# A change to a kernel

A Trainium2 kernel in raw Bass. Each change is traced through the code before it is run; then its result is given, and at the end why.

## The reference

~~~python
import numpy as np
import jax
import jax.numpy as jnp
def _softmax(x, axis=-1):
    return jax.nn.softmax(x, axis=axis)
def _gelu(x):
    return jax.nn.gelu(x, approximate=True)
def _silu(x):
    return jax.nn.silu(x)
def _sigmoid(x):
    return jax.nn.sigmoid(x)
def _layernorm(x, axis=-1, eps=1e-05):
    m = jnp.mean(x, axis=axis, keepdims=True)
    v = jnp.var(x, axis=axis, keepdims=True)
    return (x - m) / jnp.sqrt(v + eps)
def _scatter_add(tgt, idx, src, axis=0):
    return tgt.at[idx].add(src)
def _segment_sum(src, seg, n):
    return jax.ops.segment_sum(src, seg, n)
kernel_name = 'mk_adj_resnorm_d2_adj_r2_86e014'
def setup_inputs(seed: int=0):
    np.random.seed(seed)
    _w = jnp.asarray
    def _rec_inputs():
        import jax
        import jax.numpy as jnp
        _gk = jax.random.key(seed)
        x = -0.0002928 + 1 * jax.random.normal(jax.random.fold_in(_gk, 1), (16, 512, 256), jnp.float32)
        _a = jax.random.bernoulli(jax.random.fold_in(_gk, 2), 0.00390625, (16, 512, 512))
        _a = jnp.logical_or(_a, jnp.swapaxes(_a, -1, -2))
        _a = jnp.logical_or(_a, jnp.eye(512, dtype=bool))
        adj = _a.astype(jnp.int32)
        return (x, adj)
    x, adj = _rec_inputs()
    def _L0_gnn_setup():
        import jax, jax.numpy as jnp
        import numpy as np
        L = 3
        D = 256
        B, N = (8, 512)
        EPS = 1e-05
        def layernorm(x, gamma, beta):
            mu = jnp.mean(x, axis=-1, keepdims=True)
            var = jnp.var(x, axis=-1, keepdims=True)
            return (x - mu) * jax.lax.rsqrt(var + EPS) * gamma + beta
        key = jax.random.key(seed)
        ks = jax.random.split(key, 12)
        s = 1.0 / np.sqrt(D)
        node_features = jax.random.normal(ks[0], (B, N, D), dtype=jnp.float32)
        adjacency_matrix = jax.random.randint(ks[1], (B, N, N), 0, 2, dtype=jnp.int32)
        return {'node_features': node_features, 'adjacency_matrix': adjacency_matrix, 'attn_w': jax.random.normal(ks[2], (L, 2 * D), dtype=jnp.float32) * (1.0 / np.sqrt(2 * D)), 'attn_b': jax.random.normal(ks[3], (L,), dtype=jnp.float32) * 0.01, 'W1': jax.random.normal(ks[4], (L, D, 4 * D), dtype=jnp.float32) * s, 'b1': jnp.zeros((L, 4 * D), dtype=jnp.float32), 'W2': jax.random.normal(ks[5], (L, 4 * D, D), dtype=jnp.float32) * (1.0 / np.sqrt(4 * D)), 'b2': jnp.zeros((L, D), dtype=jnp.float32), 'g1': jnp.ones((L, D), dtype=jnp.float32), 'beta1': jnp.zeros((L, D), dtype=jnp.float32), 'g2': jnp.ones((L, D), dtype=jnp.float32), 'beta2': jnp.zeros((L, D), dtype=jnp.float32)}
    _L0_gnn_all = _L0_gnn_setup()
    _L0_gnn_in = {k: v for k, v in _L0_gnn_all.items() if k in ('attn_w', 'attn_b', 'W1', 'b1', 'W2', 'b2', 'g1', 'beta1', 'g2', 'beta2')}
    del _L0_gnn_all
    def _L1_gnn_setup():
        import jax, jax.numpy as jnp
        import numpy as np
        ALPHA = 0.2
        K_NUM = 16
        NEG_INF = -9000000000000000.0
        key = jax.random.key(seed)
        k1, k2, k3, k4 = jax.random.split(key, 4)
        B, N, F_in, F_out = (4, 1024, 256, 256)
        h = jax.random.normal(k1, (B, N, F_in), dtype=jnp.float32)
        adj = jax.random.randint(k2, (B, N, N), 0, 2, dtype=jnp.int32)
        def xavier(k, shape, gain=1.414):
            fan_in, fan_out = (shape[0], shape[1])
            bound = gain * np.sqrt(6.0 / (fan_in + fan_out))
            return jax.random.uniform(k, shape, jnp.float32, -bound, bound)
        W = xavier(k3, (F_in, F_out))
        a = xavier(k4, (2 * F_out, 1))
        return {'h': h, 'adj': adj, 'W': W, 'a': a}
    _L1_gnn_all = _L1_gnn_setup()
    _L1_gnn_in = {k: v for k, v in _L1_gnn_all.items() if k in ('W', 'a')}
    del _L1_gnn_all
    return {'x': x, 'adj': adj, 'L0_gnn_attn_w': _L0_gnn_in['attn_w'], 'L0_gnn_attn_b': _L0_gnn_in['attn_b'], 'L0_gnn_W1': _L0_gnn_in['W1'], 'L0_gnn_b1': _L0_gnn_in['b1'], 'L0_gnn_W2': _L0_gnn_in['W2'], 'L0_gnn_b2': _L0_gnn_in['b2'], 'L0_gnn_g1': _L0_gnn_in['g1'], 'L0_gnn_beta1': _L0_gnn_in['beta1'], 'L0_gnn_g2': _L0_gnn_in['g2'], 'L0_gnn_beta2': _L0_gnn_in['beta2'], 'L1_gnn_W': _L1_gnn_in['W'], 'L1_gnn_a': _L1_gnn_in['a']}
def reference(x, adj, L0_gnn_attn_w, L0_gnn_attn_b, L0_gnn_W1, L0_gnn_b1, L0_gnn_W2, L0_gnn_b2, L0_gnn_g1, L0_gnn_beta1, L0_gnn_g2, L0_gnn_beta2, L1_gnn_W, L1_gnn_a):
    import jax
    import jax.numpy as jnp
    def _L0_gnn_ref(node_features, adjacency_matrix, attn_w, attn_b, W1, b1, W2, b2, g1, beta1, g2, beta2):
        import jax, jax.numpy as jnp
        import numpy as np
        L = 3
        D = 256
        B, N = (8, 512)
        EPS = 1e-05
        def layernorm(x, gamma, beta):
            mu = jnp.mean(x, axis=-1, keepdims=True)
            var = jnp.var(x, axis=-1, keepdims=True)
            return (x - mu) * jax.lax.rsqrt(var + EPS) * gamma + beta
        n = adjacency_matrix.shape[-1]
        mask = adjacency_matrix.astype(jnp.float32) + jnp.eye(n, dtype=jnp.float32) > 0
        x = node_features
        d = x.shape[-1]
        for l in range(attn_w.shape[0]):
            si = x @ attn_w[l, :d]
            sj = x @ attn_w[l, d:]
            scores = si[:, :, None] + sj[:, None, :] + attn_b[l]
            scores = jnp.where(scores >= 0, scores, 0.2 * scores)
            scores = jnp.where(mask, scores, -jnp.inf)
            attn = jax.nn.softmax(scores, axis=-1)
            agg = jnp.einsum('bij,bjd->bid', attn, x)
            h = layernorm(x + agg, g1[l], beta1[l])
            ff = jax.nn.gelu(h @ W1[l] + b1[l], approximate=False) @ W2[l] + b2[l]
            x = layernorm(h + ff, g2[l], beta2[l])
        return x
    def _L1_gnn_ref(h, adj, W, a):
        import jax, jax.numpy as jnp
        import numpy as np
        ALPHA = 0.2
        K_NUM = 16
        NEG_INF = -9000000000000000.0
        F_out = W.shape[1]
        Wh = jnp.einsum('bnf,fo->bno', h, W)
        a1, a2 = (a[:F_out, 0], a[F_out:, 0])
        e_src = Wh @ a1
        e_dst = Wh @ a2
        e = e_src[:, :, None] + e_dst[:, None, :]
        e = jnp.where(e > 0, e, ALPHA * e)
        e = jnp.where(adj > 0, e, NEG_INF)
        attention = jax.nn.softmax(e, axis=2)
        topk_vals = jax.lax.top_k(attention, K_NUM)[0]
        kth = topk_vals[:, :, -1:]
        attention = jnp.where(attention < kth, 0.0, attention)
        h_prime = jnp.einsum('bij,bjo->bio', attention, Wh)
        return jax.nn.elu(h_prime)
    x = _layernorm(x + _L0_gnn_ref(x, adj, L0_gnn_attn_w, L0_gnn_attn_b, L0_gnn_W1, L0_gnn_b1, L0_gnn_W2, L0_gnn_b2, L0_gnn_g1, L0_gnn_beta1, L0_gnn_g2, L0_gnn_beta2), axis=-1)
    x = _layernorm(x + _L1_gnn_ref(x, adj, L1_gnn_W, L1_gnn_a), axis=-1)
    return x
_drawn_inputs = setup_inputs
def setup_inputs(seed=0):
    import zlib
    import numpy as np
    out = dict(_drawn_inputs(seed))
    spreads = {'L0_gnn_b1': (0.0, 0.1),
     'L0_gnn_b2': (0.0, 0.1),
     'L0_gnn_g1': (1.0, 0.2),
     'L0_gnn_beta1': (0.0, 0.1),
     'L0_gnn_g2': (1.0, 0.2),
     'L0_gnn_beta2': (0.0, 0.1)}
    factors = {'L0_gnn_attn_b': 64.0}
    for name, (base, spread) in spreads.items():
        noise = np.random.default_rng([zlib.crc32(name.encode()), seed]).standard_normal(out[name].shape)
        drawn = base * np.exp(spread * noise) if base else spread * noise
        out[name] = jnp.asarray(drawn.astype(out[name].dtype))
    for name, factor in factors.items():
        out[name] = (out[name] * factor).astype(out[name].dtype)
    return out
~~~

## The kernel

This version passes the check below. Parts that the changes do not touch are left out, as marked.

~~~python
import concourse.bass as bass
from concourse import mybir
from contextlib import ExitStack
B, N, D, F = 16, 512, 256, 1024
FFN_LAYERS = 3
LAST = FFN_LAYERS
LAYERS = FFN_LAYERS + 1
P = 128
NT = N // P
DT = D // P
FT = F // P
EPS = 1e-5
SLOPE = 0.2
MASKED = 9e15
TOP = 16
STREAMS = LAYERS
ORDER = (2, 1, 0, 3)
ROUNDS = B + LAYERS - 1
SLOTS = ROUNDS * LAYERS
HIDDEN = 3
BODY = STREAMS * LAYERS
FIRST_STEP = -3
LOOP_FIRST = (LAYERS - 1) * LAYERS + 2
LOOP_COUNT = (SLOTS - LAYERS * (LAYERS - 1) - 2 - LOOP_FIRST) // BODY
def slot(j):
    if not 0 <= j < SLOTS:
        return None
    layer = ORDER[j % LAYERS]
    b = j // LAYERS - layer
    return (layer, b) if 0 <= b < B else None
def is_ffn(j):
    return slot(j) is not None and slot(j)[0] < FFN_LAYERS
def is_last(j):
    return slot(j) is not None and slot(j)[0] == LAST
def is_skip(j):
    return slot(j) is not None and slot(j)[0] == FFN_LAYERS - 1
def is_first(j):
    return slot(j) is not None and slot(j)[0] == 0
def is_any(j):
    return slot(j) is not None
def before(kind, j):
    return sum(1 for m in range(max(0, min(j, SLOTS))) if kind(m))
def hidden(k, f):
    return (FT * before(is_ffn, k) + f) % HIDDEN
def scores_at(k):
    return 4 if is_last(k + 1) else 6
class Step:
    def __init__(self, k, turn=None):
        self.k, self.turn = k, turn
    def count(self, kind, j, per, extra=0):
        c = per * before(kind, j) + extra
        if self.turn is None:
            return c
        return self.turn * (per * (before(kind, LOOP_FIRST + BODY) - before(kind, LOOP_FIRST))) + c
    def batch(self, j):
        b = slot(j)[1]
        return b if self.turn is None else self.turn * STREAMS + b
def run_steps(engine, step):
    for k in range(FIRST_STEP, LOOP_FIRST):
        step(Step(k))
    with engine.Fori(0, LOOP_COUNT) as turn:
        for k in range(LOOP_FIRST, LOOP_FIRST + BODY):
            step(Step(k, turn))
    for k in range(LOOP_FIRST + LOOP_COUNT * BODY, SLOTS + 1):
        step(Step(k))
def gnn_kernel(nc, x, adj, attn_w, attn_b, W1, b1, W2, b2, g1, beta1, g2, beta2, W, a, out):
    f32, f32r, bf16, i32 = (mybir.dt.float32, mybir.dt.float32r, mybir.dt.bfloat16, mybir.dt.int32)
    ALU = mybir.AluOpType
    ACT = mybir.ActivationFunctionType
# ... lines 70 to 73 left out
    with ctx:
        def sb(name, shape, dt=f32):
            return ctx.enter_context(nc.sbuf_tensor(name, shape, dt))
        def bank(name):
            return ctx.enter_context(nc.psum_tensor(name, [P, 512], f32))
        def sem(name):
            return ctx.enter_context(nc.semaphore(name))
# ... lines 81 to 88 left out
        g1_b = sb("g1_b", [P, FFN_LAYERS, D])
        beta1_b = sb("beta1_b", [P, FFN_LAYERS, D])
        g2_b = sb("g2_b", [P, FFN_LAYERS, D])
        beta2_b = sb("beta2_b", [P, FFN_LAYERS, D])
# ... lines 93 to 97 left out
        feat = [sb(f"feat{q}", [P, NT, D]) for q in range(STREAMS)]
        mask = [sb(f"mask{q}", [P, NT, N], bf16) for q in range(STREAMS)]
        wh = sb("wh", [P, NT, D])
        prob = [sb(f"prob{i}", [P, NT, N]) for i in range(2)]
        small = sb("small", [P, N])
        hid = [sb(f"hid{i}", [P, NT, D]) for i in range(2)]
# ... lines 104 to 115 left out
        stats = {n: sb(f"stats_{n}", [P, NT, 6]) for n in ("att", "fin", "ffn", "skip")}
        mom = {n: sb(f"mom_{n}", [P, NT, 2]) for n in ("att", "fin", "ffn", "skip")}
        veps = {n: sb(f"veps_{n}", [P, NT]) for n in ("att", "fin", "ffn", "skip")}
        rstd = {n: sb(f"rstd_{n}", [P, NT]) for n in ("att", "fin", "ffn", "skip")}
        tb = [bank(f"tb{i}") for i in range(2)]
# ... lines 121 to 142 left out
        xT_out = sem("xT_out")
# ... lines 144 to 151 left out
        xT_copied = sem("xT_copied")
        wh_copied = sem("wh_copied")
        elu_exp = sem("elu_exp")
# ... lines 155 to 159 left out
        elu_in = sem("elu_in")
        ab_read = sem("ab_read")
        last_ab_read = sem("last_ab_read")
        att_var = sem("att_var")
# ... lines 164 to 169 left out
        ffn_norm = sem("ffn_norm")
# ... lines 171 to 179 left out
        skip_rstd = sem("skip_rstd")
        def stream(j):
            return slot(j)[1] % STREAMS
        chunks = []
# ... lines 184 to 192 left out
        def staged(c):
            return hid[c % 2][:, :, :].rearrange("p t d -> p (t d)")
# ... lines 195 to 201 left out
        N_CONSTS = 10
        block = ctx.enter_context(nc.Block())
        @block.sync
        def _(sp):
            for n, (dst, src) in enumerate(load_views()):
                if n:
                    src = src.partition_broadcast(P)
                sp.dma_start(dst, src).then_inc(consts_loaded, 16)
            with nc.allow_non_contiguous_dma(reason="one small load of a bias, turned"):
                sp.dma_start(b1_col[:, :], b1.rearrange("l (f p) -> p (l f)", p=P)).then_inc(consts_loaded, 16)
            for c, (src, hi, lo) in enumerate(chunks):
                if c >= 2:
                    sp.wait_ge(weights_lo, c - 1)
                dst = staged(c)
                if len(src.shape) == 3:
                    dst = dst.rearrange("p (f n) -> p f n", n=D)
                sp.dma_start(dst, src).then_inc(weights_in[c % 2], 16)
            def step(s):
                k = s.k
                j = k + 3
                if is_first(j):
                    if is_last(k):
                        sp.wait_ge(fin_sum, s.count(is_last, k + 1, 1))
                    elif before(is_first, j):
                        sp.wait_ge(dots_done, s.count(is_any, j - 3, 1))
                    sp.dma_start(feat[stream(j)][:, :, :], x_v[s.batch(j)]).then_inc(x_loaded, 16)
                if is_last(k - 1):
                    sp.wait_ge(fin_norm, s.count(is_last, k, 1))
                    sp.dma_start(out_v[s.batch(k - 1)], wh[:, :, :]).then_inc(stored, 16)
            run_steps(sp, step)
            sp.wait_ge(stored, 16 * B)
        @block.gpsimd
        def _(pool):
# ... lines 235 to 241 left out
            pool.wait_ge(consts_loaded, 16 * N_CONSTS)
            def power(kind):
                return g.tensor_tensor(rstd[kind][:, :], veps[kind][:, :], minus_half[:, :], ALU.pow)
            def may_wait():
                g.tensor_tensor(waited[:, :], minus_half[:, :], minus_half[:, :], ALU.mult)
                pool.drain()
            def load_adjacency(s, j):
                if is_first(j):
                    if before(is_any, j - 2):
                        pool.wait_ge(masked_done, s.count(is_any, j - 2, NT))
                        may_wait()
                    g.dma_start(mask[stream(j)][:, :, :], adj_v[s.batch(j)]).then_inc(adj_loaded, 16)
                if is_last(j):
                    pool.wait_ge(masked_done, s.count(is_any, j - 6, NT))
                    may_wait()
                    for t in range(NT):
# ... lines 258 to 277 left out
            def score_sum(s, j, t):
                pool.wait_ge(relu_done, s.count(is_any, j, NT, t + 1))
                p = prob[j % 2][:, t, :]
                g.tensor_tensor(p, p, small[:, :], ALU.add).then_inc(score_made, 1)
            def step(s):
                k = s.k
                if is_ffn(k):
                    l = slot(k)[0]
                    pool.wait_ge(hT_out, s.count(is_ffn, k + 1, DT))
                    h = hid[k % 2][:, :, :]
                    bias = b2_b[:, l:l + 1, :].to_broadcast([P, NT, D])
                    g.tensor_tensor(h, h, bias, ALU.add).then_inc(plus_b2, 1)
                if is_skip(k - 2):
                    pool.wait_ge(skip_var, s.count(is_skip, k - 1, 1))
                    power("skip").then_inc(skip_rstd, 1)
                if is_ffn(k - 1):
                    pool.wait_ge(ffn_var, s.count(is_ffn, k, 1))
                    power("ffn").then_inc(ffn_rstd, 1)
                load_adjacency(s, k + 4)
                if is_skip(k - 1):
                    pool.wait_ge(ffn_norm, s.count(is_ffn, k, 1))
                    may_wait()
                    g.dma_start(feat[stream(k - 1)][:, :, :], x_v[s.batch(k - 1)], accum_op=ALU.add)\
                     .then_inc(skip_added, 16)
                for t in range(NT):
                    masks(s, k + 2, t)
                if is_ffn(k + 1):
                    pool.wait_ge(att_var, s.count(is_ffn, k + 2, 1))
                    power("att").then_inc(att_rstd, 1)
                if is_last(k - 1):
                    pool.wait_ge(fin_var, s.count(is_last, k, 1))
                    power("fin").then_inc(fin_rstd, 1)
                if is_any(k + 2):
                    for t in range(NT):
                        score_sum(s, k + 2, t)
            run_steps(pool, step)
        @block.scalar
        def _(act):
            ac = nc.scalar
            for c, (src, hi, lo) in enumerate(chunks):
                act.wait_ge(weights_in[c % 2], 16 * (c // 2 + 1))
                ac.activation(hi, staged(c), ACT.Copy).then_inc(weights_hi, 1)
            act.wait_ge(consts_loaded, 16 * N_CONSTS)
            def exponentials(s, j, t):
                act.wait_ge(masked_done, s.count(is_any, j, NT, t + 1))
                p = prob[j % 2][:, t, :]
                ac.activation(p, p, ACT.Exp, bias=low[:, j % 2, t:t + 1], scale=-1.0,
                              accum_out=den[:, j % 2, t:t + 1]).then_inc(exp_done, 1)
            def copy_pT(s, j, t):
                if is_last(j):
                    turned, copied, kind, bank = last_pT_out, last_pT_copied, is_last, tb[1]
                else:
                    turned, copied, kind, bank = pT_out, pT_copied, is_ffn, tb[t % 2]
                act.wait_ge(turned, s.count(kind, j, NT, t + 1))
                ac.activation(prob[j % 2][:, t, :], bank[:, :], ACT.Copy).then_inc(copied, 1)
            def source_scores(s, j, t):
                if t == 0:
                    act.wait_ge(sj_out, s.count(is_any, j + 1, 1))
                    if before(is_any, j):
                        act.wait_ge(score_made, s.count(is_any, j, NT))
                    ac.activation(small[:, :], sj[:, :], ACT.Copy, scale=SLOPE).then_inc(small_done, 1)
                    act.wait_ge(small_done, s.count(is_any, j + 1, 1))
                    if is_last(j - 2):
                        act.wait_ge(last_agg_out, s.count(is_last, j - 1, NT))
                ac.activation(prob[j % 2][:, t, :], small[:, :], ACT.Relu, bias=source[:, j % 2, t:t + 1],
                              scale=(1.0 - SLOPE) / SLOPE).then_inc(relu_done, 1)
            def step(s):
                k = s.k
                for f in range(FT):
                    if is_ffn(k):
                        l = slot(k)[0]
                        act.wait_ge(up_out, s.count(is_ffn, k, FT, f + 1))
                        if f >= HIDDEN or before(is_ffn, k):
                            act.wait_ge(down_out, s.count(is_ffn, k, FT, f + 1 - HIDDEN))
                        if f >= 2 or before(is_ffn, k):
                            act.wait_ge(gl_done, s.count(is_ffn, k, FT, f - 1))
                        b, i = b1_col[:, l * FT + f:l * FT + f + 1], hidden(k, f)
                        ac.activation(gh[:, i, :], fb[f % 2][:, :], ACT.Gelu, bias=b)
                        ac.activation(gf[:, f % 2, :], fb[f % 2][:, :], ACT.Gelu, bias=b).then_inc(gelu_done, 1)
                    if is_any(k + 1) and f == 1 and not is_last(k):
                        for t in range(NT):
                            exponentials(s, k + 1, t)
                    if is_last(k - 1) and f == 1:
                        act.wait_ge(elu_in, s.count(is_last, k, 1))
                        ac.activation(wh[:, :, :], wh[:, :, :], ACT.Exp).then_inc(elu_exp, 1)
                    j = k + 2
                    if f == 1 and is_last(j):
                        if before(is_last, j):
                            act.wait_ge(stored, s.count(is_last, j, 16))
                        for h in range(2):
                            act.wait_ge(wh_out, s.count(is_last, j, 2, h + 1))
                            rows = wh[:, 2 * h:2 * h + 2, :].rearrange("p t d -> p (t d)")
                            ac.activation(rows, ab[h][:, :], ACT.Copy).then_inc(wh_copied, 1)
                    if is_ffn(k + 1):
                        if f == 1:
                            copy_pT(s, k + 1, 0)
                            copy_pT(s, k + 1, 1)
                        if f in ((1,) if is_last(k) else (2, 3)):
                            copy_pT(s, k + 1, 2 if is_last(k) else f)
                            if is_last(k):
                                copy_pT(s, k + 1, 3)
                        if f == 6:
                            for d in range(DT):
                                act.wait_ge(hT_out, s.count(is_ffn, k + 1, DT, d + 1))
                                ac.activation(hTh[:, d, :], tb[d][:, :], ACT.Copy).then_inc(hTh_done, 1)
                    if is_last(k) and 2 <= f <= 5:
                        copy_pT(s, k, f - 2)
                    if is_last(k + 1):
                        if is_any(k + 2) and f in (4, 5):
                            source_scores(s, k + 2, 2 * f - 8)
                            source_scores(s, k + 2, 2 * f - 7)
                    else:
                        if is_any(k + 2) and f == 7 and not is_last(k):
                            source_scores(s, k + 2, 0)
                            source_scores(s, k + 2, 1)
                    if f == 0 and is_any(k + 1) and not is_last(k):
                        if is_last(k - 1):
                            source_scores(s, k + 1, 0)
                            source_scores(s, k + 1, 1)
                        source_scores(s, k + 1, 2)
                        source_scores(s, k + 1, 3)
                if is_last(k + 1):
                    if is_any(k + 2):
                        for t in range(NT):
                            exponentials(s, k + 2, t)
                j = k + 3
                if is_last(j):
                    for d in range(DT):
                        act.wait_ge(xT_out, s.count(is_last, j, DT, d + 1))
                        ac.activation(prob[j % 2][:, d, :], tb[d][:, :], ACT.Copy).then_inc(xT_copied, 1)
            run_steps(act, step)
        @block.vector
        def _(dve):
            v = nc.vector
            for c, (src, hi, lo) in enumerate(chunks):
                dve.wait_ge(weights_hi, c + 1)
                v.tensor_tensor(lo, staged(c), hi.bitcast(f32), ALU.subtract).then_inc(weights_lo, 1)
            dve.wait_ge(consts_loaded, 16 * N_CONSTS)
            def moments(kind, rows, done):
                dve.drain()
                for t in range(NT):
                    v.bn_aggr(mom[kind][:, t, :], stats[kind][:, t, :])
                dve.drain()
                v.tensor_scalar(veps[kind][:, :], mom[kind][:, :, 1], EPS, None, ALU.add).then_inc(done, 1)
            def variance(kind, rows, done):
                dve.drain()
                for t in range(NT):
                    v.bn_stats(stats[kind][:, t, :], rows[:, t, :])
                moments(kind, rows, done)
            def centre(kind, rows, gamma):
                for t in range(NT):
                    v.scalar_tensor_tensor(out=rows[:, t, :], in0=rows[:, t, :], scalar=mom[kind][:, t, 0:1],
                                           in1=gamma, op0=ALU.subtract, op1=ALU.mult)
                dve.drain()
            def scale(kind, rows, dst, beta, done):
                for t in range(NT):
                    last = v.scalar_tensor_tensor(out=dst[:, t, :], in0=rows[:, t, :], scalar=rstd[kind][:, t:t + 1],
                                                  in1=beta, op0=ALU.mult, op1=ALU.add)
                last.then_inc(done, 1)
            def normalise(kind, rows, dst, done):
                for t in range(NT):
                    last = v.tensor_scalar(dst[:, t, :], rows[:, t, :], mom[kind][:, t, 0:1],
                                           rstd[kind][:, t:t + 1], ALU.subtract, ALU.mult)
                last.then_inc(done, 1)
            def cut(s, j, t):
                p, rest = prob[j % 2][:, t, :], ab[1][:, :]
                dve.wait_ge(exp_done, s.count(is_any, j, NT, t + 1))
                v.tensor_copy(carrier[:, 0, t:t + 1], minus_half[:, t:t + 1])
                v.max(top[:, t % 2, 0:8], p)
                dve.drain()
                v.match_replace(rest, top[:, t % 2, 0:8], p, -1.0)
                dve.drain()
                v.max(top[:, t % 2, 8:16], rest)
                dve.drain()
                v.scalar_tensor_tensor(out=p, in0=p, scalar=top[:, t % 2, TOP - 1:TOP], in1=p,
                                       op0=ALU.is_ge, op1=ALU.mult).then_inc(cut_done, 1)
            def masked_scores(s, j, t):
                dve.wait_ge(score_made, s.count(is_any, j, NT, t + 1))
                if t == 0:
                    dve.wait_ge(mask_made, s.count(is_first, j + 1, NT))
                    if before(is_last, j + 1):
                        dve.wait_ge(diag_made, s.count(is_last, j + 1, NT))
                v.tensor_copy(carrier[:, 1, t:t + 1], minus_half[:, t:t + 1])
                p = prob[j % 2][:, t, :]
                v.tensor_tensor_reduce(out=p, in0=p, in1=mask[stream(j)][:, t, :], scale=-1.0, scalar=3e38, op0=ALU.add,
                                       op1=ALU.min, accum_out=low[:, j % 2, t:t + 1]).then_inc(masked_done, 1)
            def dots(s, j, n):
                l = slot(j)[0]
                if l == LAST:
                    rows, vec = wh, a_b[:, n, :]
                    dve.wait_ge(wh_copied, s.count(is_last, j + 1, 2))
                else:
                    rows, vec = feat[stream(j)], attn_b_w[:, l, n, :]
                    if l == 0:
                        dve.wait_ge(x_loaded, s.count(is_first, j + 1, 16))
                for t in range(NT):
                    if is_last(j - 2):
                        products = hid[j % 2][:, t, :]
                    else:
                        products = prob[j % 2][:, 2 * n + t // 2, t % 2 * D:(t % 2 + 1) * D]
                    v.tensor_tensor_reduce(out=products, in0=rows[:, t, :], in1=vec, scale=1.0, scalar=0.0, op0=ALU.mult,
                                           op1=ALU.add, accum_out=dot[:, j % 2, n, t:t + 1])
                if n == 1 or is_last(j - 2):
                    dve.drain()
                if n == 1:
                    bias = 0.0 if l == LAST else attn_bias[:, l:l + 1]
                    v.tensor_scalar(source[:, j % 2, :], dot[:, j % 2, 0, :], bias, 1.0 - SLOPE,
                                    ALU.add, ALU.mult).then_inc(dots_done, 1)
            def attended(s, j, h):
                q, rows = stream(j), hid[j % 2]
                if h == 0:
                    dve.drain()
                    dve.wait_ge(exp_done, s.count(is_any, j + 1, NT))
                    v.reciprocal(rden[:, :], den[:, j % 2, :])
                    dve.drain()
                if is_last(j):
                    dve.wait_ge(last_agg_out, s.count(is_last, j, NT, 2 * h + 2))
                else:
                    dve.wait_ge(agg_out, s.count(is_ffn, j, NT, 2 * h + 2))
                for t in (2 * h, 2 * h + 1):
                    got = ab[h][:, (t % 2) * D:(t % 2 + 1) * D]
                    if is_last(j):
                        last = v.tensor_scalar(rows[:, t, :], got, rden[:, t:t + 1], None, ALU.mult)
                    else:
                        last = v.scalar_tensor_tensor(out=rows[:, t, :], in0=got, scalar=rden[:, t:t + 1],
                                                      in1=feat[q][:, t, :], op0=ALU.mult, op1=ALU.add)
                last.then_inc(last_ab_read if is_last(j) else ab_read, 1)
                if not is_last(j):
                    dve.drain()
                    for t in (2 * h, 2 * h + 1):
                        v.bn_stats(stats["att"][:, t, :], rows[:, t, :])
            def step(s):
                k = s.k
                for f in range(FT):
# ... lines 512 to 521 left out
                    if f == 0:
                        if is_ffn(k - 1):
                            h = hid[(k - 1) % 2]
                            dve.wait_ge(down_out, s.count(is_ffn, k, FT))
                            dve.wait_ge(plus_b2, s.count(is_ffn, k, 1))
                            for i in range(2):
                                rows = h[:, 2 * i:2 * i + 2, :].rearrange("p t d -> p (t d)")
                                v.tensor_tensor(rows, yb[i][:, :], rows, ALU.add).then_inc(ffn_sum, 1)
                    if f == 1:
                        if is_ffn(k - 1):
                            variance("ffn", hid[(k - 1) % 2], ffn_var)
                    if f == 2 and is_ffn(k - 1):
                        l, h = slot(k - 1)[0], hid[(k - 1) % 2]
                        centre("ffn", h, g2_b[:, l, :])
                        dve.wait_ge(ffn_rstd, s.count(is_ffn, k, 1))
                        scale("ffn", h, feat[stream(k - 1)], beta2_b[:, l, :], ffn_norm)
                        dve.drain()
                    if is_ffn(k + 1):
                        l, h = slot(k + 1)[0], hid[(k + 1) % 2]
                        if f == 3:
                            attended(s, k + 1, 0)
                        if f == 4:
                            attended(s, k + 1, 1)
                            moments("att", h, att_var)
                            centre("att", h, g1_b[:, l, :])
                        if f == 5:
                            dve.wait_ge(att_rstd, s.count(is_ffn, k + 2, 1))
                            scale("att", h, h, beta1_b[:, l, :], att_norm)
                        if f == 6:
                            for d in range(DT):
                                dve.wait_ge(hTh_done, s.count(is_ffn, k + 1, DT, d + 1))
                                v.tensor_tensor(hTl[:, d, :], tb[d][:, :], hTh[:, d, :].bitcast(f32), ALU.subtract)\
                                 .then_inc(hTl_done, 1)
                    if is_any(k + 2) and f in ((2, 3) if is_last(k + 1) else (3, 5)):
                        dots(s, k + 2, f // 3 if is_last(k + 1) else (f - 3) // 2)
                    if is_last(k + 1):
                        if 3 <= f < 6:
                            cut(s, k + 1, f - 3)
                        if f in (6, 7) and is_any(k + 2):
                            masked_scores(s, k + 2, 2 * (f - 6))
                            masked_scores(s, k + 2, 2 * (f - 6) + 1)
                        if f == 7:
                            cut(s, k + 1, 3)
                    if f == 6 and is_skip(k - 1):
                        q = stream(k - 1)
                        dve.wait_ge(skip_added, s.count(is_skip, k, 16))
                        v.tensor_copy(carrier[:, 2, :], minus_half[:, :])
                        variance("skip", feat[q], skip_var)
                    if f == 6 and is_last(k):
                        attended(s, k, 0)
                        attended(s, k, 1)
                        dve.drain()
                        v.tensor_scalar(wh[:, :, :], hid[k % 2][:, :, :], 0.0, None, ALU.min).then_inc(elu_in, 1)
                    if is_last(k - 1):
                        if f == 2:
                            dve.wait_ge(elu_exp, s.count(is_last, k, 1))
                            v.scalar_tensor_tensor(out=wh[:, :, :], in0=wh[:, :, :], scalar=-1.0,
                                                   in1=feat[stream(k - 1)][:, :, :], op0=ALU.add, op1=ALU.add)
                            dve.drain()
                            v.scalar_tensor_tensor(out=wh[:, :, :], in0=hid[(k - 1) % 2][:, :, :], scalar=0.0,
                                                   in1=wh[:, :, :], op0=ALU.max, op1=ALU.add).then_inc(fin_sum, 1)
                        if f == 4:
                            variance("fin", wh, fin_var)
                        if f == 7:
                            dve.wait_ge(fin_rstd, s.count(is_last, k, 1))
                            normalise("fin", wh, wh, fin_norm)
                    if f == 7 and is_skip(k - 3):
                        q = stream(k - 3)
                        dve.wait_ge(skip_rstd, s.count(is_skip, k - 2, 1))
                        normalise("skip", feat[q], feat[q], skip_norm)
            run_steps(dve, step)
        @block.tensor
        def _(pe):
# ... lines 595 to 597 left out
            pe.wait_ge(weights_lo, len(chunks))
            def transpose4(dst, tiles):
                for n, tile in enumerate(tiles):
                    last = te.transpose(dst[:, n * P:(n + 1) * P], tile, ident[:, :])
                return last
            def targets(s, j):
                pe.wait_ge(dots_done, s.count(is_any, j + 1, 1))
                if is_ffn(j - 1):
                    pe.wait_ge(hTh_done, s.count(is_ffn, j - 1, DT, 1))
                    pe.wait_ge(hTl_done, s.count(is_ffn, j - 1, DT, 1))
                transpose4(sj, [dot[:, j % 2, 1, t:t + 1].to_broadcast([P, P]) for t in range(NT)])\
                    .then_inc(sj_out, 1)
            def turn(s, j, t):
                if is_last(j):
                    pe.wait_ge(cut_done, s.count(is_last, j, NT, t + 1))
                    if t:
                        pe.wait_ge(last_pT_copied, s.count(is_last, j, NT, t))
                else:
                    pe.wait_ge(exp_done, s.count(is_any, j, NT, t + 1))
                    if t >= 2:
                        pe.wait_ge(pT_copied, s.count(is_ffn, j, NT, t - 1))
                b = 1 if is_last(j) else t % 2
                transpose4(tb[b], [prob[j % 2][:, t, i * P:(i + 1) * P] for i in range(NT)])\
                    .then_inc(last_pT_out if is_last(j) else pT_out, 1)
            def aggregate(s, j, t):
                if is_last(j):
                    x_rows, done = wh, last_agg_out
                    if t % 2 == 0 and is_ffn(j + 1):
                        pe.wait_ge(ab_read, s.count(is_ffn, j + 1, 2, t // 2 + 1))
                    pe.wait_ge(last_pT_copied, s.count(is_last, j, NT, t + 1))
                else:
                    x_rows, done = feat[stream(j)], agg_out
                    if t % 2 == 0:
                        if before(is_ffn, j):
                            pe.wait_ge(ab_read, s.count(is_ffn, j, 2))
                        if is_last(j - 2):
                            pe.wait_ge(last_ab_read, s.count(is_last, j, 2))
                        if is_last(j - 1):
                            pe.wait_ge(cut_done, s.count(is_last, j, NT))
                        if is_last(j + 1):
                            pe.wait_ge(wh_copied, s.count(is_last, j + 2, 2))
                    pe.wait_ge(pT_copied, s.count(is_ffn, j, NT, t + 1))
                for i in range(NT):
                    last = te.matmul(ab[t // 2][:, (t % 2) * D:(t % 2 + 1) * D],
                                     prob[j % 2][:, t, i * P:(i + 1) * P], x_rows[:, i, :],
                                     start=(i == 0), stop=(i == NT - 1))
                last.then_inc(done, 1)
            def up(s, k, f):
                l = slot(k)[0]
                if f >= 2 or before(is_ffn, k):
                    pe.wait_ge(gelu_done, s.count(is_ffn, k, FT, f - 1))
                cols = slice(f * P, (f + 1) * P)
                for n, (w, h) in enumerate([(w1h, hTh), (w1l, hTh), (w1h, hTl)]):
                    for d in range(DT):
                        if f == 0 and n != 1:
                            pe.wait_ge((hTh_done, None, hTl_done)[n], s.count(is_ffn, k, DT, d + 1))
                        last = te.matmul(fb[f % 2][:, :], w[:, l, d, cols], h[:, d, :],
                                         start=(n == 0 and d == 0), stop=(n == 2 and d == DT - 1))
                last.then_inc(up_out, 1)
            def down(s, k, f):
                l = slot(k)[0]
                pe.wait_ge(gl_done, s.count(is_ffn, k, FT, f + 1))
                for t in range(NT):
                    if f == 0 and t % 2 == 0 and before(is_ffn, k):
                        pe.wait_ge(ffn_sum, s.count(is_ffn, k, 2, t // 2 - 1))
                    rows = yb[t // 2][:, (t % 2) * D:(t % 2 + 1) * D]
                    for n, (g, w) in enumerate([(gh, w2h), (gh, w2l), (gl, w2h)]):
                        i = hidden(k, f) if g is gh else f % 2
                        last = te.matmul(rows, g[:, i, t * P:(t + 1) * P], w[:, l, f, :],
                                         start=(f == 0 and n == 0 and t % 2 == 0),
                                         stop=(f == FT - 1 and n == 2), skip_group_check=True)
                last.then_inc(down_out, 1)
            def turn_features(s, j):
                q = stream(j)
                pe.wait_ge(skip_norm, s.count(is_skip, j - 3, 1))
                pe.wait_ge(small_done, s.count(is_any, j, 1))
                for d in range(DT):
                    transpose4(tb[d], [feat[q][:, t, d * P:(d + 1) * P] for t in range(NT)]).then_inc(xT_out, 1)
            def features(s, j):
                pe.wait_ge(ab_read, s.count(is_ffn, j - 1, 2))
                for d in range(DT):
                    pe.wait_ge(xT_copied, s.count(is_last, j, DT, d + 1))
                for t in range(NT):
                    for d in range(DT):
                        last = te.matmul(ab[t // 2][:, (t % 2) * D:(t % 2 + 1) * D],
                                         prob[j % 2][:, d, t * P:(t + 1) * P], wg[:, d, :],
                                         start=(d == 0), stop=(d == DT - 1))
                    if t % 2:
                        last.then_inc(wh_out, 1)
            def step(s):
                k = s.k
                for f in range(FT):
                    if is_ffn(k + 1) and f in (2, 3) and not is_last(k):
                        turn(s, k + 1, f)
                    if is_ffn(k):
                        if f + 2 < FT:
                            up(s, k, f + 2)
                        down(s, k, f)
                    if f == 0 and is_last(k + 2):
                        features(s, k + 2)
                    if is_ffn(k + 1):
                        if f == 1:
                            turn(s, k + 1, 0)
                            turn(s, k + 1, 1)
                        if is_last(k):
                            if f == 1:
                                turn(s, k + 1, 2)
                                aggregate(s, k + 1, 0)
                                turn(s, k + 1, 3)
                                for t in range(1, NT):
                                    aggregate(s, k + 1, t)
                        else:
                            if 1 <= f <= 3:
                                aggregate(s, k + 1, f - 1)
                            if f == 3:
                                aggregate(s, k + 1, 3)
                    if is_last(k):
                        if 2 <= f <= 5:
                            turn(s, k, f - 2)
                        if 4 <= f <= 5:
                            aggregate(s, k, f - 4)
                    if is_ffn(k + 1):
                        if f == 5:
                            if is_last(k):
                                pe.wait_ge(last_pT_copied, s.count(is_last, k + 1, NT))
                            pe.wait_ge(att_norm, s.count(is_ffn, k + 2, 1))
                            h = hid[(k + 1) % 2]
                            for d in range(DT):
                                transpose4(tb[d], [h[:, t, d * P:(d + 1) * P] for t in range(NT)]).then_inc(hT_out, 1)
                    if f == 5 and is_last(k):
                        aggregate(s, k, 2)
                        aggregate(s, k, 3)
                    if is_ffn(k + 1):
                        if f == 6:
                            up(s, k + 1, 0)
                        if f == 7:
                            up(s, k + 1, 1)
                    if f == scores_at(k) and is_any(k + 2):
                        targets(s, k + 2)
                if is_last(k + 3):
                    turn_features(s, k + 3)
            run_steps(pe, step)
_INS = ["x", "adj", "L0_gnn_attn_w", "L0_gnn_attn_b", "L0_gnn_W1", "L0_gnn_b1", "L0_gnn_W2", "L0_gnn_b2",
        "L0_gnn_g1", "L0_gnn_beta1", "L0_gnn_g2", "L0_gnn_beta2", "L1_gnn_W", "L1_gnn_a"]
_OUT = (B, N, D)
def kernel(**inputs):
    import numpy as np
    import concourse.bacc as bacc
    from concourse import mybir as mb
    from concourse.bass_utils import run_bass_kernel_spmd
    nc = bacc.Bacc("TRN2", target_bir_lowering=False, num_devices=1)
    arrays, args = {}, []
    for name in _INS:
        v = np.ascontiguousarray(inputs[name])
        arrays[f"in_{name}"] = v
        args.append(nc.dram_tensor(f"in_{name}", v.shape, mb.dt.from_np(v.dtype), kind="ExternalInput").ap())
    args.append(nc.dram_tensor("out_0", _OUT, mb.dt.float32, kind="ExternalOutput").ap())
# ... lines 755 to 758 left out
~~~

## The check

Each version is built for the chip and then run in the instruction-level simulator with its race detector on. The run must end, and the outputs must be finite and agree with the reference within bounds. A version can fail by a data race, a semaphore race, a deadlock, NaN or inf, wrong values, a read of memory that it has not written, or a refusal by the build. The simulator fills memory that was never written with NaN and refuses most reads of bytes that still belong to an earlier tile.

## Change 1, to the kernel above

~~~diff
--- before.py
+++ after.py
@@ -42,6 +42,8 @@
     return sum(1 for m in range(max(0, min(j, SLOTS))) if kind(m))
 def hidden(k, f):
     return (FT * before(is_ffn, k) + f) % HIDDEN
+def dots_at(k):
+    return (2, 3) if is_last(k + 1) else (5, 6) if is_last(k) else (3, 5)
 def scores_at(k):
     return 4 if is_last(k + 1) else 6
 class Step:
@@ -354,13 +356,20 @@
                         b, i = b1_col[:, l * FT + f:l * FT + f + 1], hidden(k, f)
                         ac.activation(gh[:, i, :], fb[f % 2][:, :], ACT.Gelu, bias=b)
                         ac.activation(gf[:, f % 2, :], fb[f % 2][:, :], ACT.Gelu, bias=b).then_inc(gelu_done, 1)
+                    if f == 0 and is_any(k + 1) and not is_last(k):
+                        if is_last(k - 1):
+                            source_scores(s, k + 1, 0)
+                            source_scores(s, k + 1, 1)
+                        source_scores(s, k + 1, 2)
+                        source_scores(s, k + 1, 3)
                     if is_any(k + 1) and f == 1 and not is_last(k):
                         for t in range(NT):
                             exponentials(s, k + 1, t)
-                    if is_last(k - 1) and f == 1:
-                        act.wait_ge(elu_in, s.count(is_last, k, 1))
-                        ac.activation(wh[:, :, :], wh[:, :, :], ACT.Exp).then_inc(elu_exp, 1)
                     j = k + 2
+                    if f == 0 and is_last(j):
+                        for d in range(DT):
+                            act.wait_ge(xT_out, s.count(is_last, j, DT, d + 1))
+                            ac.activation(prob[j % 2][:, d, :], tb[d][:, :], ACT.Copy).then_inc(xT_copied, 1)
                     if f == 1 and is_last(j):
                         if before(is_last, j):
                             act.wait_ge(stored, s.count(is_last, j, 16))
@@ -372,39 +381,29 @@
                         if f == 1:
                             copy_pT(s, k + 1, 0)
                             copy_pT(s, k + 1, 1)
-                        if f in ((1,) if is_last(k) else (2, 3)):
-                            copy_pT(s, k + 1, 2 if is_last(k) else f)
-                            if is_last(k):
-                                copy_pT(s, k + 1, 3)
+                        if f == (1 if is_last(k) else 2):
+                            copy_pT(s, k + 1, 2)
+                            copy_pT(s, k + 1, 3)
                         if f == 6:
                             for d in range(DT):
                                 act.wait_ge(hT_out, s.count(is_ffn, k + 1, DT, d + 1))
                                 ac.activation(hTh[:, d, :], tb[d][:, :], ACT.Copy).then_inc(hTh_done, 1)
+                    if is_last(k - 1) and f == 1:
+                        act.wait_ge(elu_in, s.count(is_last, k, 1))
+                        ac.activation(wh[:, :, :], wh[:, :, :], ACT.Exp).then_inc(elu_exp, 1)
                     if is_last(k) and 2 <= f <= 5:
                         copy_pT(s, k, f - 2)
                     if is_last(k + 1):
-                        if is_any(k + 2) and f in (4, 5):
-                            source_scores(s, k + 2, 2 * f - 8)
-                            source_scores(s, k + 2, 2 * f - 7)
-                    else:
-                        if is_any(k + 2) and f == 7 and not is_last(k):
-                            source_scores(s, k + 2, 0)
-                            source_scores(s, k + 2, 1)
-                    if f == 0 and is_any(k + 1) and not is_last(k):
-                        if is_last(k - 1):
-                            source_scores(s, k + 1, 0)
-                            source_scores(s, k + 1, 1)
-                        source_scores(s, k + 1, 2)
-                        source_scores(s, k + 1, 3)
+                        if is_any(k + 2) and f in (5, 6):
+                            source_scores(s, k + 2, 2 * f - 10)
+                            source_scores(s, k + 2, 2 * f - 9)
+                    elif is_any(k + 2) and f == 7 and not is_last(k):
+                        source_scores(s, k + 2, 0)
+                        source_scores(s, k + 2, 1)
                 if is_last(k + 1):
                     if is_any(k + 2):
                         for t in range(NT):
                             exponentials(s, k + 2, t)
-                j = k + 3
-                if is_last(j):
-                    for d in range(DT):
-                        act.wait_ge(xT_out, s.count(is_last, j, DT, d + 1))
-                        ac.activation(prob[j % 2][:, d, :], tb[d][:, :], ACT.Copy).then_inc(xT_copied, 1)
             run_steps(act, step)
         @block.vector
         def _(dve):
@@ -530,17 +529,24 @@
                     if f == 1:
                         if is_ffn(k - 1):
                             variance("ffn", hid[(k - 1) % 2], ffn_var)
+                    if f == 2 and is_last(k) and is_ffn(k + 1):
+                        attended(s, k + 1, 0)
                     if f == 2 and is_ffn(k - 1):
-                        l, h = slot(k - 1)[0], hid[(k - 1) % 2]
-                        centre("ffn", h, g2_b[:, l, :])
+                        centre("ffn", hid[(k - 1) % 2], g2_b[:, slot(k - 1)[0], :])
+                    if f == 3 and is_last(k) and is_ffn(k + 1):
+                        h = hid[(k + 1) % 2]
+                        attended(s, k + 1, 1)
+                        moments("att", h, att_var)
+                        centre("att", h, g1_b[:, slot(k + 1)[0], :])
+                    if f == (4 if is_last(k) else 2) and is_ffn(k - 1):
                         dve.wait_ge(ffn_rstd, s.count(is_ffn, k, 1))
-                        scale("ffn", h, feat[stream(k - 1)], beta2_b[:, l, :], ffn_norm)
+                        scale("ffn", hid[(k - 1) % 2], feat[stream(k - 1)], beta2_b[:, slot(k - 1)[0], :], ffn_norm)
                         dve.drain()
                     if is_ffn(k + 1):
                         l, h = slot(k + 1)[0], hid[(k + 1) % 2]
-                        if f == 3:
+                        if f == 3 and not is_last(k):
                             attended(s, k + 1, 0)
-                        if f == 4:
+                        if f == 4 and not is_last(k):
                             attended(s, k + 1, 1)
                             moments("att", h, att_var)
                             centre("att", h, g1_b[:, l, :])
@@ -552,15 +558,15 @@
                                 dve.wait_ge(hTh_done, s.count(is_ffn, k + 1, DT, d + 1))
                                 v.tensor_tensor(hTl[:, d, :], tb[d][:, :], hTh[:, d, :].bitcast(f32), ALU.subtract)\
                                  .then_inc(hTl_done, 1)
-                    if is_any(k + 2) and f in ((2, 3) if is_last(k + 1) else (3, 5)):
-                        dots(s, k + 2, f // 3 if is_last(k + 1) else (f - 3) // 2)
+                    if is_any(k + 2) and f in dots_at(k):
+                        dots(s, k + 2, dots_at(k).index(f))
                     if is_last(k + 1):
-                        if 3 <= f < 6:
-                            cut(s, k + 1, f - 3)
-                        if f in (6, 7) and is_any(k + 2):
-                            masked_scores(s, k + 2, 2 * (f - 6))
-                            masked_scores(s, k + 2, 2 * (f - 6) + 1)
+                        if 4 <= f < 7:
+                            cut(s, k + 1, f - 4)
                         if f == 7:
+                            if is_any(k + 2):
+                                for t in range(NT):
+                                    masked_scores(s, k + 2, t)
                             cut(s, k + 1, 3)
                     if f == 6 and is_skip(k - 1):
                         q = stream(k - 1)
@@ -580,7 +586,7 @@
                             dve.drain()
                             v.scalar_tensor_tensor(out=wh[:, :, :], in0=hid[(k - 1) % 2][:, :, :], scalar=0.0,
                                                    in1=wh[:, :, :], op0=ALU.max, op1=ALU.add).then_inc(fin_sum, 1)
-                        if f == 4:
+                        if f == 6:
                             variance("fin", wh, fin_var)
                         if f == 7:
                             dve.wait_ge(fin_rstd, s.count(is_last, k, 1))
@@ -687,13 +693,19 @@
             def step(s):
                 k = s.k
                 for f in range(FT):
-                    if is_ffn(k + 1) and f in (2, 3) and not is_last(k):
-                        turn(s, k + 1, f)
+                    if is_ffn(k + 1) and not is_last(k):
+                        if f == 2:
+                            turn(s, k + 1, 2)
+                        if f == 3:
+                            aggregate(s, k + 1, 2)
+                            aggregate(s, k + 1, 3)
                     if is_ffn(k):
                         if f + 2 < FT:
                             up(s, k, f + 2)
                         down(s, k, f)
                     if f == 0 and is_last(k + 2):
+                        turn_features(s, k + 2)
+                    if f == 1 and is_last(k + 2):
                         features(s, k + 2)
                     if is_ffn(k + 1):
                         if f == 1:
@@ -707,10 +719,10 @@
                                 for t in range(1, NT):
                                     aggregate(s, k + 1, t)
                         else:
-                            if 1 <= f <= 3:
+                            if f == 2:
+                                turn(s, k + 1, 3)
+                            if f in (1, 2):
                                 aggregate(s, k + 1, f - 1)
-                            if f == 3:
-                                aggregate(s, k + 1, 3)
                     if is_last(k):
                         if 2 <= f <= 5:
                             turn(s, k, f - 2)
@@ -734,8 +746,6 @@
                             up(s, k + 1, 1)
                     if f == scores_at(k) and is_any(k + 2):
                         targets(s, k + 2)
-                if is_last(k + 3):
-                    turn_features(s, k + 3)
             run_steps(pe, step)
 _INS = ["x", "adj", "L0_gnn_attn_w", "L0_gnn_attn_b", "L0_gnn_W1", "L0_gnn_b1", "L0_gnn_W2", "L0_gnn_b2",
         "L0_gnn_g1", "L0_gnn_beta1", "L0_gnn_g2", "L0_gnn_beta2", "L1_gnn_W", "L1_gnn_a"]
~~~

### Trace

1. The hunks, in order.
- `dots_at`: new DVE placement of `dots`, (5, 6) when `is_last(k)`.
- ACT: `source_scores` at f=0 moves up; the `xT_copied` copies (tb to prob) move from the end of step j-3 to f=0 of step j-2; both late `copy_pT` go to f=2; the ELU exp (`wh`) moves below them; `source_scores` under `is_last(k+1)` moves to f=5, 6.
- DVE: when `is_last(k)`, `attended(k+1)` moves from f=3, 4 to f=2, 3, and the ffn `scale` moves from f=2 to f=4. These touch `hid`, `feat`, `ab`, `stats`, `mom`.
- DVE: `cut` moves to f=4..7, `masked_scores` to f=7, the "fin" variance to f=6.
- PE: `turn(3)` and the aggregates are regrouped; `turn_features` goes to f=0 and `features` to f=1 of step j-2.

2. Slot kinds. `ORDER = (2, 1, 0, 3)` makes j%4 = 0 skip (layer 2), 1 layer 1, 2 layer 0, 3 last. The first valid last slot is 15, since b = 15//4 - 3 = 0; slot(3) gives b = -3 and is None. Around k=15, slot(14) = (0, 3) and slot(16) = (2, 2), so `is_ffn(k - 1)` and `is_ffn(k + 1)` are both true. Steps 14 to 29 are the loop body.

3. Does the later `turn_features` overwrite live data in tb? At k=13 it runs at f=0 for j=15. tb's earlier contents, hT of slot 13, were read by `hTh_done` and `hTl_done`, and `up(s, k, 0)` in step 12 already waited for both. `pe.wait_ge(small_done, s.count(is_any, j, 1))` covers slot 14, whose `source_scores(…, 0)` is issued by ACT at step 12, f=7. The `skip_norm` count is of skips below j-3 = 12, the latest normalised at step 11, f=7. At f=1 `features` waits for both `xT_copied` before `turn(s, k + 1, 0)` rewrites tb[0]. No overwrite there.

4. Is prob[15%2] free when ACT copies xT into it? Slot 13 used that buffer; its aggregates end in step 12, before the transposes in PE order. The Trainium skill's tensor page says matmuls complete in program order, so `xT_out` implies those reads are over. The later writer, `dots(s, k + 2, n)`, first waits `wh_copied`, which follows `features`. Ordered.

5. Can the `copy_pT` regrouping deadlock? PE on an ffn step: f=1 does up 3, down 1, turn 0, turn 1, aggregate 0; f=2 does turn 2, up 4, down 2, turn 3, aggregate 1; f=3 starts with aggregates 2 and 3. `turn(2)` needs one copy and `turn(3)` two, both issued by ACT at f=1. ACT's copy 3 at f=2 needs turn 3, behind down 2, which needs `gl_done` for f=2; gelu 2 precedes the copies in ACT order. The lines that raise `gl_done` are left out. The printed waits form no cycle. The ELU exp now sits behind copies 0 and 1, which need only exponentials already issued on ACT, so DVE's `elu_exp` wait at f=2 can be met.

6. The DVE move at k=15, run by hand. f=0 leaves the ffn sum of slot 14 in `hid[(k - 1) % 2]` = hid[0]. f=1: `variance("ffn", hid[(k - 1) % 2], ffn_var)` takes its moments from hid[0]. f=2 now begins with `attended(s, k + 1, 0)`, j=16.

7. Where does that call write? `q, rows = stream(j), hid[j % 2]` gives hid[16%2] = hid[0]. There are only two buffers: `hid = [sb(f"hid{i}", [P, NT, D]) for i in range(2)]`, which the diff leaves alone. For t = 0, 1 the instruction `v.scalar_tensor_tensor(out=rows[:, t, :], in0=got, scalar=rden…, in1=feat[q]…)` replaces rows 0 and 1 of hid[0]. Has slot 14's data been consumed by then? Only its mean and variance have. `centre("ffn", hid[(k - 1) % 2], …)` comes after, in the same f=2, so it subtracts slot 14's means from slot 16's attention rows 0 and 1.

8. Continue the step. f=3: `attended(s, k + 1, 1)` overwrites rows 2 and 3, then `centre("att", h, …)` works on all four rows of hid[0]. f=4: `scale("ffn", hid[(k - 1) % 2], feat[stream(k - 1)], …)` reads those rows and writes feat[3]. So feat[3] receives slot 16's attention residual multiplied by slot 14's `rstd`, in place of slot 14's normalised ffn output. f=5: `scale("att", h, h, …)` finishes hid[0], whose rows 0 and 1 also carry an extra ffn centring and a factor `g2_b`. Both the layer-0 result of batch 3 and the attention result of batch 2 are wrong. In the old order `scale` ended at f=2 and `attended` wrote from f=3 on, so the buffer was handed over cleanly.

9. Could a wait or an alias save it? `attended` waits on `exp_done` and `agg_out` only; neither delays it beyond the later instructions of its own DVE stream. No semaphore puts `centre` and `scale` first, because they come later in that same stream. The overwrite happens on every schedule, at each step with k%4 = 3 where all three slots are valid.

10. Would a race be met before the values are? The hid[0] accesses are all on DVE. `attended` with h=0 starts with `dve.drain()`, and a drain follows its writes before `bn_stats`. Between that `bn_stats` read of rows 0 and 1 and `centre`'s in-place write there is no drain: a write after a read on one engine. The Trainium skill calls the vector queue strict FIFO and reports hazards for same-engine reads after writes; it does not say that a later instruction's write can precede an earlier read. This is a lesser possibility. `dots` at f=5 reads feat[3], but `scale` at f=4 is followed by `dve.drain()`.

11. The rest of DVE. For k=14, the `cut`s at f=4..6 wait `exp_done`, from ACT f=1. `masked_scores` at f=7 needs `relu_done` from ACT f=5, 6, then the Pool sums; the `sj_out` behind them comes from PE f=4, after dots at f=2, 3. All can be met. At k=16 `variance("fin", …)` at f=6 precedes the `fin_rstd` wait at f=7; Pool reaches its `power("fin")` after `att_var` from f=4. At k=15 dots at 5 and 6 precede PE `targets` at f=6. No printed cycle.

12. Are the wrong values finite? `veps` for "ffn" comes from true data before the overwrite, and the "att" moments for rows 0 and 1 are taken before centring, so every `pow` gets a positive number. The overwritten data are ordinary floats, and later layers normalise them. The error is of order one and reaches the following layers of those batches.

13. Weighing. The certain fault is the early `attended(k + 1)` into the hid buffer still holding slot k-1's ffn sum, giving finite wrong outputs. A race report on the undrained `bn_stats` and `centre` pair is only possible, and the moved waits show no deadlock. The forecast is that the run ends with values differing from the reference.

Verdict before the run: it gives wrong values (chance of passing: 4 in 100).

### Result

The version gave wrong values.

~~~text
output 0 (16, 512, 256): relative error 7.564e-01 (under 2e-2 is asked for); farthest at (8, 321, 195): -3.750087022781372 for 2.3354856967926025
~~~

## Trying a fix

Steps 6 to 8 of the trace found it: `attended(s, k + 1, 0)` overwrites the `hid` buffer whose ffn sum still awaits `scale`. The finite relative error 7.564e-01, farthest at (8, 321, 195), fits such mixed activations. The repair finishes `scale` before the first `attended`, keeping the latter at f=2.

~~~diff
--- before.py
+++ after.py
@@ -530,6 +530,4 @@
                         if is_ffn(k - 1):
                             variance("ffn", hid[(k - 1) % 2], ffn_var)
-                    if f == 2 and is_last(k) and is_ffn(k + 1):
-                        attended(s, k + 1, 0)
                     if f == 2 and is_ffn(k - 1):
                         centre("ffn", hid[(k - 1) % 2], g2_b[:, slot(k - 1)[0], :])
@@ -539,5 +537,5 @@
                         moments("att", h, att_var)
                         centre("att", h, g1_b[:, slot(k + 1)[0], :])
-                    if f == (4 if is_last(k) else 2) and is_ffn(k - 1):
+                    if f == 2 and is_ffn(k - 1):
                         dve.wait_ge(ffn_rstd, s.count(is_ffn, k, 1))
                         scale("ffn", hid[(k - 1) % 2], feat[stream(k - 1)], beta2_b[:, slot(k - 1)[0], :], ffn_norm)
@@ -545,5 +543,5 @@
                     if is_ffn(k + 1):
                         l, h = slot(k + 1)[0], hid[(k + 1) % 2]
-                        if f == 3 and not is_last(k):
+                        if f == (2 if is_last(k) else 3):
                             attended(s, k + 1, 0)
                         if f == 4 and not is_last(k):
~~~

On a last step f=2 now runs `centre`, `scale` and its drain on slot k-1, and only then `attended(s, k + 1, 0)`; f=3 keeps the second half. The buffer is handed over whole. The new order needs `ffn_rstd` by f=2, which Pool raises from the f=1 variance with no wait on `attended`, so no cycle appears. No count changes. The remaining risk is a second fault in the other moved lines, such as the tb or prob handover beside left-out lines. Chance of passing: 87 in 100.

The patched version passed the check.

The passing run confirms that finishing slot k-1's `scale` before `attended(s, k + 1, 0)` cures the fault; the patched version was not run on a chip. The patch gives up one part of the change: on last steps `scale` no longer waits until f=4, so the DVE again needs `ffn_rstd` at f=2, before `attended`. The early `attended` at f=2 and 3 stays. Hunks that the patch left alone were not tested one by one.

## Why change 1 failed

The fault is a buffer reused too early inside the DVE's own stream. The rule comes from the code: `hid` has two buffers, and k-1 and k+1 have the same parity, so slot k+1 may be written only after the last read of slot k-1's rows.

Before the change, `scale` finished at f=2 and `attended` began at f=3, which protected the same buffer. A chip executing the same in-order DVE stream would compute the same wrong values (not run).

The trace in hindsight. The trace's forecast was right, and steps 7 and 8 decided it.

Step 1 is false in "both late `copy_pT` go to f=2": off last steps copy 2 was already at f=2 and only copy 3 moved, and on last steps both stay at f=1. This did not affect the finding.

Step 10 is false in "The hid[0] accesses are all on DVE": Pool adds the bias to `hid[k % 2]`, and PE transposes `hid[(k + 1) % 2]` at f=5. Those accesses are ordered by the waits on `att_norm`, `hT_out` and `plus_b2`, and the overwrite of steps 6 to 8 lies in the DVE's own stream.

Step 5 rests partly on the left-out lines that raise `gl_done`, and step 11 passes over Pool's left-out `masks`. Step 5 is also too strong where it says that copies 0 and 1 "need only exponentials already issued on ACT": turns 0 and 1 follow down 1 in PE order, and that waits for `gl_done`. The failing run ended with values, so it settles both deadlock doubts for that version, and step 10's undrained `bn_stats` and `centre` pair was not what was reported. The patched version lacks that pair, since its ffn `centre` precedes `attended`, and `moments` drains before the "att" `centre`.

To carry over. When a change moves a writer of a double-buffered tile ahead of another slot's work on the same engine, work out both modulo-2 indices and check that every later read of the old contents still precedes the first new write.
